# A change to a kernel

A Trainium2 kernel in raw Bass. Each change is traced through the code before it is run; then its result is given, and at the end why.

## The inputs

From the reference program:

~~~python
kernel_name = 'mk_gnn_resnorm_d1_gnn_r8_a45830'
_drawn_inputs = setup_inputs
def setup_inputs(seed: int=0):
    np.random.seed(seed)
    _w = jnp.asarray
    def _rec_inputs():
        import jax
        import jax.numpy as jnp
        _gk = jax.random.key(seed)
        x = -0.000202 + 1 * jax.random.normal(jax.random.fold_in(_gk, 1), (6250, 128), jnp.float32)
        src = jax.random.randint(jax.random.fold_in(_gk, 2), (200000,), 0, 6250, jnp.int32)
        dst = jax.random.randint(jax.random.fold_in(_gk, 3), (200000,), 0, 6250, jnp.int32)
        _o = jnp.argsort(dst, stable=True)
        src = src[_o]
        dst = dst[_o]
        edge_type_3 = jax.random.randint(jax.random.fold_in(_gk, 12), (200000,), 0, 3, jnp.int32)
        return (x, src, dst, edge_type_3)
    x, src, dst, edge_type_3 = _rec_inputs()
    def _L0_gnn_setup():
        import jax, jax.numpy as jnp
        import numpy as np
        N_NODES = 6250
        N_EDGES = 37500
        INPUT_DIM = 128
        HIDDEN_DIM = 256
        NUM_HEADS = 8
        HEAD_DIM = HIDDEN_DIM // NUM_HEADS
        NUM_EDGE_TYPES = 3
        key = jax.random.key(seed)
        ks = jax.random.split(key, 12)
        s_in = 1.0 / np.sqrt(INPUT_DIM)
        s_hid = 1.0 / np.sqrt(HIDDEN_DIM)
        return {'node_features': jax.random.normal(ks[0], (N_NODES, INPUT_DIM), jnp.float32), 'edges': jax.random.randint(ks[1], (N_EDGES, 2), 0, N_NODES), 'edge_types': jax.random.randint(ks[2], (N_EDGES,), 0, NUM_EDGE_TYPES), 'Wq': jax.random.normal(ks[3], (HIDDEN_DIM, INPUT_DIM), jnp.float32) * s_in, 'bq': jax.random.normal(ks[4], (HIDDEN_DIM,), jnp.float32) * s_in, 'Wk': jax.random.normal(ks[5], (HIDDEN_DIM, INPUT_DIM), jnp.float32) * s_in, 'bk': jax.random.normal(ks[6], (HIDDEN_DIM,), jnp.float32) * s_in, 'Wv': jax.random.normal(ks[7], (HIDDEN_DIM, INPUT_DIM), jnp.float32) * s_in, 'bv': jax.random.normal(ks[8], (HIDDEN_DIM,), jnp.float32) * s_in, 'edge_emb': jax.random.normal(ks[9], (NUM_EDGE_TYPES, HIDDEN_DIM), jnp.float32), 'Wo': jax.random.normal(ks[10], (INPUT_DIM, HIDDEN_DIM), jnp.float32) * s_hid, 'bo': jax.random.normal(ks[11], (INPUT_DIM,), jnp.float32) * s_hid}
    _L0_gnn_all = _L0_gnn_setup()
    _L0_gnn_in = {k: v for k, v in _L0_gnn_all.items() if k in ('Wq', 'bq', 'Wk', 'bk', 'Wv', 'bv', 'edge_emb', 'Wo', 'bo')}
    del _L0_gnn_all
    return {'x': x, 'src': src, 'dst': dst, 'edge_type_3': edge_type_3, 'L0_gnn_Wq': _L0_gnn_in['Wq'], 'L0_gnn_bq': _L0_gnn_in['bq'], 'L0_gnn_Wk': _L0_gnn_in['Wk'], 'L0_gnn_bk': _L0_gnn_in['bk'], 'L0_gnn_Wv': _L0_gnn_in['Wv'], 'L0_gnn_bv': _L0_gnn_in['bv'], 'L0_gnn_edge_emb': _L0_gnn_in['edge_emb'], 'L0_gnn_Wo': _L0_gnn_in['Wo'], 'L0_gnn_bo': _L0_gnn_in['bo']}
def setup_inputs(seed=0):
    import zlib
    import numpy as np
    out = dict(_drawn_inputs(seed))
    spreads = {}
    factors = {'L0_gnn_bq': 5.462, 'L0_gnn_bk': 5.102}
    for name, (base, spread) in spreads.items():
        noise = np.random.default_rng([zlib.crc32(name.encode()), seed]).standard_normal(out[name].shape)
        drawn = base * np.exp(spread * noise) if base else spread * noise
        out[name] = jnp.asarray(drawn.astype(out[name].dtype))
    for name, factor in factors.items():
        out[name] = (out[name] * factor).astype(out[name].dtype)
    return out
~~~

## The kernel

This version passes the check below. Parts that the changes do not touch are left out, as marked.

~~~python
import numpy as np
import concourse.bass as bass
from concourse import mybir
from contextlib import ExitStack
FP32 = mybir.dt.float32
BF16 = mybir.dt.bfloat16
I32 = mybir.dt.int32
U32 = mybir.dt.uint32
ALU = mybir.AluOpType
ACT = mybir.ActivationFunctionType
AX = mybir.AxisListType
P = 128
N = 6250
E = 200000
D = 128
HD = 256
H = 8
DH = HD // H
# ... lines 19 to 22 left out
SCALE = 1.0 / float(np.sqrt(np.float32(DH)))
GT = 8
# ... lines 25 to 27 left out
HI = NT + 1
PADKEY = NT * P + P - 1
KCOLS = KINDS * NT
SLOTS = 8
BLOCKS = (E + (SLOTS - 1) * N) // SLOTS
NS = -(-BLOCKS // P)
TPS = SLOTS
SUP = P * SLOTS
BT = 4
RB = 8
BPT = 4
TROWS = N + P
def build(nc, x, src, dst, kind, wq, bq, wk, bk, wv, bv, emb, wo, bo, out):
    with ExitStack() as ctx:
        def sb(name, shape, dt=FP32, c=ctx):
            return c.enter_context(nc.sbuf_tensor(name, shape, dt))
        def sem(name):
            return ctx.enter_context(nc.semaphore(name))
# ... lines 46 to 48 left out
        rec = nc.dram_tensor("rec", [NS * SUP, 2], I32).ap()
        sums = nc.dram_tensor("sums", [TROWS, HD], FP32).ap()
        ident = sb("ident", [P, P])
        below = sb("below", [P, P])
        above = sb("above", [P, P])
        iota_row_i = sb("iota_row_i", [P, KCOLS], I32)
        iota_row = sb("iota_row", [P, KCOLS], BF16)
        part_i = sb("part_i", [P, 1], I32)
# ... lines 57 to 59 left out
        own = sb("own", [P, BPT])
        trash = sb("trash", [P, 1])
        wot = sb("wot", [P, 2, D])
        perm = sb("perm", [P, P])
# ... lines 64 to 72 left out
        DCH = sem("DCH")
        pass_sp, pass_pool, pass_pe = sem("pass_sp"), sem("pass_pool"), sem("pass_pe")
        with ExitStack() as c0:
# ... lines 76 to 86 left out
            pw = c0.enter_context(nc.psum_tensor("pw", [P, 1024], FP32))
            px = c0.enter_context(nc.psum_tensor("px", [P, 2, 512], FP32))
            pq = c0.enter_context(nc.psum_tensor("pq", [P, 2, 2, 512], FP32))
            HALF = 3 * HD // 2
# ... lines 91 to 197 left out
                def link(ins):
                    chain[0] += 1
                    ins.then_inc(DCH, 1)
                    dve.wait_ge(DCH, chain[0])
# ... lines 202 to 237 left out
        with ExitStack() as c1:
# ... lines 239 to 253 left out
            pt = c1.enter_context(nc.psum_tensor("pt", [P, 2, 512], FP32))
            hist = c1.enter_context(nc.psum_tensor("hist", [P, 512], FP32))
# ... lines 256 to 272 left out
            def _(pe):
# ... lines 274 to 284 left out
                def count(g, par):
                    pe.wait_ge(onehots, g + 1)
                    for k in range(GT):
                        last = pe.matmul(hist[:, 0:KCOLS], oh_lo[:, par, k, :], oh_kh[:, par, k, :],
# ... lines 289 to 296 left out
            def _(dve):
                chain = [0]
                def link(ins):
                    chain[0] += 1
                    ins.then_inc(DCH, 1)
                    dve.wait_ge(DCH, chain[0])
# ... lines 303 to 329 left out
                def onehot(g, par, first):
# ... lines 331 to 335 left out
                    for k in range(GT):
                        dve.tensor_scalar(oh_lo[:, par, k, :], iota_row[:, 0:P], win[:, par, 0, k:k + 1], None, ALU.is_equal)
                        last = dve.tensor_scalar(oh_kh[:, par, k, :], iota_row[:, :], win[:, par, 1, k:k + 1], None, ALU.is_equal)
# ... lines 339 to 362 left out
        with ExitStack() as c2:
# ... lines 364 to 385 left out
            block = c2.enter_context(nc.Block())
            @block.sync
            def _(sp):
                def load(g, par, first):
                    if not first:
                        sp.wait_ge(krow_read, g - 1)
                        sp.sem_inc(pass_sp, 1)
                    sp.dma_start(krow[:, par, :], key_rows[bass.ds(g * GT, GT), :].rearrange("t e -> (t e)")
                                 .unsqueeze(0).to_broadcast([P, GT * P])).then_inc(krow_in[par], 16)
# ... lines 395 to 447 left out
            def _(dve):
                chain = [0]
                def link(ins):
                    chain[0] += 1
                    ins.then_inc(DCH, 1)
                    dve.wait_ge(DCH, chain[0])
                def step(g, par, do_oh, do_sel, gs=None, early=False):
                    q = 1 - par
                    if do_oh:
                        for n, a in enumerate((key_c, dst_c, lo_c, hi_c)):
                            last = dve.tensor_copy(win2[:, par, n, :], a[:, bass.ds(g * GT, GT)])
                        link(last)
                        dve.wait_ge(krow_in[par], 16 * (g // 2 + 1) if isinstance(g, int) else 8 * (g - par) + 16)
                        link(dve.tensor_scalar(lrow[:, :], krow[:, par, :], P - 1, None, ALU.bitwise_and))
                    for k in range(GT):
                        if do_oh:
                            dve.tensor_scalar(oh_e[:, par, k, :], iota_row[:, 0:P], win2[:, par, 2, k:k + 1], None, ALU.is_equal)
                            dve.tensor_scalar(oh_h[:, par, k, :], iota_row[:, 0:HI], win2[:, par, 3, k:k + 1], None, ALU.is_equal)
                            last = dve.tensor_scalar(oh_t[:, par, k, :], lrow[:, k * P:(k + 1) * P], part_f[:, 0:1], None, ALU.is_equal)
                            if k == GT - 1:
                                last.then_inc(ohs, 1)
                            last = dve.scalar_tensor_tensor(junk[:, k, :], krow[:, par, k * P:(k + 1) * P], win2[:, par, 0, k:k + 1],
                                                            below[:, :], ALU.is_equal, ALU.mult, accum_out=within[:, par, k:k + 1])
                            if k == GT - 1:
                                last.then_inc(krow_read, 1)
                        if do_sel:
                            dve.wait_ge(looked, gs * GT + k + 1)
                            last = dve.scalar_tensor_tensor(junk_s[:, k, :], iota_row[:, 0:HI], win2[:, q, 3, k:k + 1],
                                                            look[:, k % 4, 0:HI], ALU.is_equal, ALU.mult,
                                                            accum_out=base[:, q, k:k + 1])
                            last.then_inc(selected, 1)
                    if do_sel:
                        dve.wait_ge(selected, gs * GT + GT)
                        link(dve.tensor_tensor(sl[:, :], base[:, q, :], within[:, q, :], ALU.add))
                        if not early:
                            dve.wait_ge(scattered[q], (GT * 16) * (gs // 2) if isinstance(gs, int) else (GT * 8) * (gs - q))
                        link(dve.tensor_copy(sli[:, 0, :], sl[:, :]))
                        link(dve.tensor_scalar(sli[:, 1, :], sli[:, 0, :], 31, 3, ALU.bitwise_and, ALU.logical_shift_left))
                        link(dve.tensor_scalar(sli[:, 2, :], sli[:, 0, :], 5, 7, ALU.logical_shift_right, ALU.bitwise_and))
                        link(dve.tensor_scalar(sli[:, 3, :], sli[:, 0, :], 8, 8, ALU.logical_shift_right, ALU.logical_shift_left))
# ... lines 488 to 490 left out
                        link(dve.tensor_tensor(place[:, q, :], sli[:, 1, :], sli[:, 3, :], ALU.bitwise_or))
                        dve.tensor_copy(junk_p[:, :], sl[:, 0:1]).then_inc(placed, 1)
                    dve.sem_clear(DCH)
                    chain[0] = 0
                step(0, 0, True, False)
                step(1, 1, True, True, 0, True)
                step(2, 0, True, True, 1, True)
                step(3, 1, True, True, 2)
                with dve.Fori(2, GROUPS // 2) as i:
                    for par in range(2):
                        step(2 * i + par, par, True, True, 2 * i + par - 1)
                step(GROUPS, 0, False, True, GROUPS - 1)
        with ExitStack() as c3:
            slot_rec = sb("slot_rec", [P, 4, TPS, 2], I32, c3)
            blk_src = sb("blk_src", [P, 4, 1], I32, c3)
            src_f = sb("src_f", [P, 2, 1], FP32, c3)
            qg = sb("qg", [P, 2, HD], FP32, c3)
            qt = sb("qt", [P, TPS, H * BPT], FP32, c3)
            qd = sb("qd", [P, 2, TPS, 4, H * BPT], FP32, c3)
# ... lines 510 to 520 stand in the diff
            mt = sb("mt", [P, 2, HD], FP32, c3)
            same = sb("same", [P, 4, P], FP32, c3)
            src_b = sb("src_b", [P, 1], FP32, c3)
            early_n = sb("early_n", [P, 1], FP32, c3)
            keep = sb("keep", [P, 2], FP32, c3)
            junk3 = sb("junk3", [P, P], FP32, c3)
            row_f = sb("row_f", [P, 1], FP32, c3)
            row_i = sb("row_i", [P, 4, 1], I32, c3)
# ... lines 529 to 536 stand in the diff
            added, kv_clear, late_clear = sem("added"), sem("kv_clear"), sem("late_clear")
            q_turned, q_spread, k_turned, scored = sem("q_turned"), sem("q_spread"), sem("k_turned"), sem("scored")
# ... lines 539 to 553 stand in the diff
                return n * (s // ring + 1) if isinstance(s, int) else n // ring * (s - k) + n
            @block.sync
            def _(sp):
                def load(s, k):
                    if not has(s, 0):
                        return
                    if has(s, 4):
                        sp.wait_ge(k_turned, 2 * s - 6)
                        sp.sem_inc(pass_sp, 1)
                    sp.dma_start(slot_rec[:, k, :, :].rearrange("p j f -> p (j f)"),
                                 rec[bass.ds(s * SUP, SUP), :].rearrange("(p j) f -> p (j f)", p=P)).then_inc(rec_in[k], 16)
                    view = rec[bass.ds(s * SUP, SUP), 1].rearrange("(q b o j) -> q b o j", q=4, b=BPT, o=SLOTS)[:, :, 0, :]
                    with nc.allow_non_contiguous_dma(reason="one source a block"):
# ... lines 567 to 577 stand in the diff
                    par = k % 2
                    if has(s, 0):
                        gp.wait_ge(rec_in[k], uses(s, k, 4, 80))
                        gp.sem_inc(pass_pool, 1)
                        if has(s, 2):
                            gp.wait_ge(q_turned, s - 1)
                            gp.sem_inc(pass_pool, 1)
                        gp.indirect_dma_start(out=qg[:, par, :], out_offset=None, in_=q_tab,
                                              in_offset=bass.IndirectOffsetOnAxis(ap=blk_src[:, k, :].bitcast(U32), axis=0),
                                              bounds_check=N - 1, oob_is_err=False).then_inc(q_in[par], 16)
                        for b in range(2):
                            r = 2 * k + b
                            if has(s, 4):
                                gp.wait_ge(valued, 2 * s + b - 7)
                                gp.sem_inc(pass_pool, 1)
                            for i in range(BT):
                                gp.indirect_dma_start(out=kv[:, r, i, :], out_offset=None, in_=kv_tab,
                                                      in_offset=bass.IndirectOffsetOnAxis(
                                                          ap=slot_rec[:, k, BT * b + i, 0:1].bitcast(U32), axis=0),
                                                      bounds_check=N - 1, oob_is_err=False).then_inc(kv_in[r], 16)
                    if has(s, ADD_LAG):
                        d = s - ADD_LAG
                        gp.wait_ge(summed_copied, d + 1)
                        gp.sem_inc(pass_pool, 1)
                        if has(d, 1):
                            gp.wait_ge(added, 16 * d)
                            gp.sem_inc(pass_pool, 1)
                        gp.indirect_dma_start(out=sums, out_offset=bass.IndirectOffsetOnAxis(
                                                  ap=row_i[:, (k - ADD_LAG) % 4, :].bitcast(U32), axis=0),
                                              in_=summed[:, (k - ADD_LAG) % 2, :], in_offset=None, bounds_check=TROWS - 1,
                                              oob_is_err=True, compute_op=ALU.add).then_inc(added, 16)
                gp.wait_ge(kv_clear, 1)
                gp.sem_inc(pass_pool, 1)
                for s in range(2):
                    body(s, s)
# ... lines 613 to 632 stand in the diff
                    for half in range(2):
                        act.wait_ge(weighed, 2 * n + half + 1)
                        t = slice(2 * half, 2 * half + 2)
                        for q in range(4):
                            r = slice(32 * q, 32 * q + 32)
                            last = act.activation(ad[r, b, 2 * H * half:2 * H * (half + 1), q, :],
                                                  at[r, b, t, :, :].rearrange("p i g c -> p (i g) c"), ACT.Copy)
                        last.then_inc(spread, 1)
# ... lines 641 to 672 stand in the diff
                    n = 2 * s + b
                    if b == 0:
# ... lines 675 to 681 stand in the diff
                    last.then_inc(scored, 1)
                def values(s, k, b):
                    n = 2 * s + b
                    if b == 0 and has(s, 2):
                        pe.wait_ge(m_turned, s - 1)
                    for half in range(2):
                        pe.wait_ge(spread, 2 * n + half + 1)
                        pe.sem_inc(pass_pe, 1)
                        for g in range(H):
                            for i in range(2 * half, 2 * half + 2):
                                last = pe.matmul(po[32 * i:32 * i + 32, k % 2, P * b:P * b + P],
                                                 kv[:, 2 * k + b, i, HD + g * DH:HD + (g + 1) * DH],
# ... lines 694 to 724 stand in the diff
                def tick(ins):
                    chain[0] += 1
                    ins.then_inc(DCH, 1)
                    return chain[0]
                def link(ins):
                    dve.wait_ge(DCH, tick(ins))
# ... lines 731 to 737 stand in the diff
                    dve.wait_ge(kv_in[r], uses(s, k, 4, 64))
# ... lines 739 to 857 stand in the diff
            sq = kv[:, :, :, :].rearrange("p a b c -> p (a b c)")[:, 0:NT * D].rearrange("p (t d) -> p t d", d=D)
            ms = sb("ms", [P, RING, HD], FP32, c4)
            mst = sb("mst", [P, 2, HD], FP32, c4)
            stat = sb("stat", [P, 3, NT], FP32, c4)
            pt4 = c4.enter_context(nc.psum_tensor("pt4", [P, 2, 512], FP32))
            py4 = c4.enter_context(nc.psum_tensor("py4", [P, 2, 512], FP32))
            x_all, steps, squared, rooted, y_out = sem("x_all"), sem("steps"), sem("squared"), sem("rooted"), sem("y_out")
            centred, cleared, varied = sem("centred"), sem("cleared"), sem("varied")
            ms_in = [sem(f"ms_in{i}") for i in range(RING)]
            ms_turned, mst_copied, out_done, x_added = sem("ms_turned"), sem("mst_copied"), sem("out_done"), sem("x_added")
            block = c4.enter_context(nc.Block())
            @block.sync
            def _(sp):
                def load(t, r):
                    sp.dma_start(ms[:, r, :], sums[bass.ds(t * P, P), :]).then_inc(ms_in[r], 16)
                for r in range(RING):
                    load(r, r)
                sp.wait_ge(cleared, 1)
                sp.dma_start(xs[:, 0:NT - 1, :], x[0:(NT - 1) * P, :].rearrange("(t p) d -> p t d", p=P)).then_inc(x_all, 16)
                sp.dma_start(xs[0:TAIL, NT - 1, :], x[(NT - 1) * P:N, :]).then_inc(x_all, 16)
                with sp.Fori(1, NT // RING) as i:
                    for r in range(RING):
                        sp.wait_ge(ms_turned, RING * i + r - 3)
                        sp.sem_inc(pass_sp, 1)
                        load(RING * i + r, r)
                sp.wait_ge(ms_turned, NT - RING)
                load(NT - 1, 0)
                sp.wait_ge(steps, 1)
                sp.dma_start(out[0:(NT - 1) * P, :].rearrange("(t p) d -> p t d", p=P), xs[:, 0:NT - 1, :]).then_inc(y_out, 16)
                sp.dma_start(out[(NT - 1) * P:N, :], xs[0:TAIL, NT - 1, :]).then_inc(y_out, 16)
                sp.wait_ge(y_out, 32)
            @block.tensor
            def _(pe):
                def tile(t, r, uses_r, first):
                    k = r % 2
                    pe.wait_ge(ms_in[r], 16 * uses_r)
                    for c in range(2):
                        last = pe.transpose(pt4[:, k, c * P:(c + 1) * P], ms[:, r, c * P:(c + 1) * P], ident[:, :])
                    last.then_inc(ms_turned, 1)
# ... lines 897 to 899 left out
                    for c in range(2):
                        last = pe.matmul(py4[:, k, 0:D], mst[:, k, c * P:(c + 1) * P], wot[:, c, :], start=(c == 0), stop=(c == 1))
                    last.then_inc(out_done, 1)
# ... lines 903 to 909 left out
            def _(act):
                def tile(t, k, first):
# ... lines 912 to 914 left out
                    act.activation(mst[:, k, :], pt4[:, k, 0:HD], ACT.Copy).then_inc(mst_copied, 1)
# ... lines 916 to 926 left out
            def _(dve):
                chain = [0]
                def link(ins):
                    chain[0] += 1
                    ins.then_inc(DCH, 1)
                    dve.wait_ge(DCH, chain[0])
# ... lines 933 to 936 left out
                for k in range(KINDS):
                    for t in range(NT):
                        last = dve.scalar_tensor_tensor(xs[:, t, :], kindw[:, k, :], counts[:, k, t:t + 1], xs[:, t, :], ALU.mult, ALU.add)
                    link(last)
                def add(t, k):
# ... lines 942 to 975 left out
~~~

## The check

Each version is built for the chip and then run in the instruction-level simulator with its race detector on. The run must end, and the outputs must be finite and agree with the reference within bounds. A version can fail by a data race, a semaphore race, a deadlock, NaN or inf, wrong values, a read of memory that it has not written, or a refusal by the build. The simulator fills memory that was never written with NaN and refuses most reads of bytes that still belong to an earlier tile. The race detector takes semaphore waits and drains, with what follows from them, as order. Queue order serves between TensorE's matmuls and transposes, except in the row-tile case below; on another engine it does not order a compute instruction's write after an earlier compute instruction's read, whatever the distance. It also counts as data races, when nothing orders them, two engines on one PSUM bank and 32-partition quadrant, reads included; two matmuls from different row tiles of one tiling mode into one bank and quadrant; and two Pool instructions in which different Q7 cores both read or both write the same 16 partitions, the cores being counted from each operand's start partition. A wait on an engine's compute instruction covers its earlier compute instructions. Most reads of SBUF or PSUM bytes last written under another tensor's name are refused, padding included.

## Change 1, to the kernel above

~~~diff
--- before.py
+++ after.py
@@ -510,11 +510,15 @@
             valid = sb("valid", [P, TPS], FP32, c3)
             mask = sb("mask", [P, 2, TPS, BPT], FP32, c3)
             kt = sb("kt", [P, 2, BT * HD], FP32, c3)
-            sc = sb("sc", [P, BT * HD], FP32, c3)
-            se = sb("se", [P, BT, H, H], FP32, c3)
-            ex = sb("ex", [P, BT, H, H], FP32, c3)
-            mx = sb("mx", [P, BT, H], FP32, c3)
-            den = sb("den", [P, BT, H], FP32, c3)
+            group_i = sb("group_i", [P, 2], I32, c3)
+            group_f = sb("group_f", [P, 2], FP32, c3)
+            take = sb("take", [P, BPT], FP32, c3)
+            gather_h = sb("gather_h", [P, BT, P], FP32, c3)
+            own_sc = sb("own_sc", [P, 2, BT * HD], FP32, c3)
+            se = sb("se", [P, 2, H, BT * H], FP32, c3)
+            ex = sb("ex", [P, 2, H, BT * H], FP32, c3)
+            mx = sb("mx", [P, BT * H], FP32, c3)
+            den = sb("den", [P, BT * H], FP32, c3)
             rm = sb("rm", [P, BT, H, BPT], FP32, c3)
             at = sb("at", [P, 2, BT, H, H * BPT], FP32, c3)
             ad = sb("ad", [P, 2, BT * H, 4, H * BPT], FP32, c3)
@@ -529,8 +533,10 @@
             summed = sb("summed", [P, 2, HD], FP32, c3)
             ps = c3.enter_context(nc.psum_tensor("ps", [P, 2, BT * HD], FP32))
             po = c3.enter_context(nc.psum_tensor("po", [P, 2, 512], FP32))
-            prow = c3.enter_context(nc.psum_tensor("prow", [P, 512], FP32))
-            psum_b = c3.enter_context(nc.psum_tensor("psum_b", [P, 512], FP32))
+            pt = c3.enter_context(nc.psum_tensor("pgat", [P, 512], FP32))
+            pmix = c3.enter_context(nc.psum_tensor("pmix", [P, 512], FP32))
+            psum_b = pmix[:, 0:HD]
+            prow, pcol = pmix[:, HD:HD + P], pmix[:, HD + P:HD + P + 1]
             rec_in = [sem(f"rec_in{i}") for i in range(4)]
             q_in = [sem("q_in0"), sem("q_in1")]
             kv_in = [sem(f"kv_in{i}") for i in range(RB)]
@@ -539,15 +545,16 @@
             shifted, exped, weighed, spread, valued = sem("shifted"), sem("exped"), sem("weighed"), sem("spread"), sem("valued")
             src_floated, src_rowed, same_built = sem("src_floated"), sem("src_rowed"), sem("same_built")
             m_turned, blocks_summed, summed_copied = sem("m_turned"), sem("blocks_summed"), sem("summed_copied")
+            picked_act, picked_dve, gathered, t_turned = sem("picked_act"), sem("picked_dve"), sem("gathered"), sem("t_turned")
             ADD_LAG = 6
             block = c3.enter_context(nc.Block())
-            def supertiles(body, first, last, peel=4):
-                for s in range(first, peel):
-                    body(s, s % 4)
-                return peel // 4, (NS - 1) // 4
-            def rest(body, last):
-                for s in range((NS - 1) // 4 * 4, last):
-                    body(s, s % 4)
+            PEEL = 8
+            LOOPS = (PEEL // 4, (NS - 2) // 4)
+            TAIL_S = LOOPS[1] * 4
+            def pick(eng_op, b, block):
+                def view(a):
+                    return a[:, b, :].rearrange("p (m b o) -> p m b o", b=BPT, o=SLOTS)[:, :, block, :]
+                return eng_op(view(own_sc), view(ps), take[:, block:block + 1])
             def has(s, lag):
                 return not isinstance(s, int) or 0 <= s - lag < NS
             def uses(s, k, ring, n):
@@ -567,11 +574,13 @@
                         for q in range(4):
                             sp.dma_start(blk_src[32 * q:32 * q + 32, k, :],
                                          view[q].rearrange("b j -> j b").unsqueeze(2)).then_inc(rec_in[k], 16)
-                lo, hi = supertiles(load, 0, NS)
-                with sp.Fori(lo, hi) as i:
+                for s in range(PEEL):
+                    load(s, s % 4)
+                with sp.Fori(*LOOPS) as i:
                     for k in range(4):
                         load(4 * i + k, k)
-                rest(load, NS)
+                for s in range(TAIL_S, NS):
+                    load(s, s % 4)
             @block.gpsimd
             def _(gp):
                 def body(s, k):
@@ -613,20 +622,30 @@
                 gp.memset(kv[:, 4:, :, :].rearrange("p a b c -> p (a b c)"), 0.0).then_inc(late_clear, 1)
                 gp.wait_ge(late_clear, 1)
                 gp.sem_inc(pass_pool, 1)
-                lo, hi = supertiles(body, 2, NS + ADD_LAG, 8)
-                with gp.Fori(lo, hi) as i:
+                for s in range(2, PEEL):
+                    body(s, s % 4)
+                with gp.Fori(*LOOPS) as i:
                     for k in range(4):
                         body(4 * i + k, k)
-                rest(body, NS + ADD_LAG)
+                for s in range(TAIL_S, NS + ADD_LAG):
+                    body(s, s % 4)
                 gp.wait_ge(added, 16 * NS)
             @block.scalar
             def _(act):
-                def exp(n):
+                def pick_two(s, b):
+                    n = 2 * s + b
+                    act.wait_ge(scored, n + 2)
+                    if not isinstance(n, int) or n >= 1:
+                        act.wait_ge(gathered, n)
+                    for block in range(2):
+                        last = pick(lambda o, i, t: act.activation(o, i, ACT.Copy, scale=t), 1 - b, block)
+                    last.then_inc(picked_act, 1)
+                def exp(n, b):
                     act.wait_ge(shifted, n + 1)
-                    if not isinstance(n, int) or n >= 1:
-                        act.wait_ge(weighed, 2 * n)
-                    act.activation(ex[:, :, :, :].rearrange("p a g h -> p (a g h)"),
-                                   se[:, :, :, :].rearrange("p a g h -> p (a g h)"), ACT.Exp, scale=SCALE).then_inc(exped, 1)
+                    if not isinstance(n, int) or n >= 2:
+                        act.wait_ge(weighed, 2 * n - 2)
+                    act.activation(ex[:, b, :, :].rearrange("p g c -> p (g c)"),
+                                   se[:, b, :, :].rearrange("p g c -> p (g c)"), ACT.Exp, scale=SCALE).then_inc(exped, 1)
                 def spread_at(n, b):
                     if not isinstance(n, int) or n >= 2:
                         act.wait_ge(valued, n - 1)
@@ -641,32 +660,33 @@
                 act.wait_ge(kv_clear, 2)
                 def body(s, k):
                     par = k % 2
+                    if has(s, 0):
+                        pick_two(s, 0)
                     if has(s, 1):
                         spread_at(2 * s - 2, 0)
+                    if has(s, 0):
+                        exp(2 * s, 0)
                     if has(s, -1):
-                        act.wait_ge(q_turned, s + 2)
-                        if has(s, 1):
-                            act.wait_ge(scored, 2 * s)
+                        pick_two(s, 1)
+                    if has(s, -2):
+                        act.wait_ge(q_turned, s + 3)
+                        if has(s, 0):
+                            act.wait_ge(scored, 2 * s + 2)
                         for q in range(4):
                             r = slice(32 * q, 32 * q + 32)
-                            last = act.activation(qd[r, 1 - par, :, q, :], qt[r, :, :], ACT.Copy)
+                            last = act.activation(qd[r, par, :, q, :], qt[r, :, :], ACT.Copy)
                         last.then_inc(q_spread, 1)
-                    if has(s, 3):
-                        act.wait_ge(blocks_summed, s - 2)
-                        if has(s, 5):
-                            act.wait_ge(added, 16 * (s - 4))
-                        act.activation(summed[:, 1 - par, :], psum_b[:, 0:HD], ACT.Copy).then_inc(summed_copied, 1)
-                    if has(s, 0):
-                        exp(2 * s)
                     if has(s, 1):
                         spread_at(2 * s - 1, 1)
                     if has(s, 0):
-                        exp(2 * s + 1)
-                lo, hi = supertiles(body, -1, NS + 3, 8)
-                with act.Fori(lo, hi) as i:
+                        exp(2 * s + 1, 1)
+                for s in range(-2, PEEL):
+                    body(s, s % 4)
+                with act.Fori(*LOOPS) as i:
                     for k in range(4):
                         body(4 * i + k, k)
-                rest(body, NS + 3)
+                for s in range(TAIL_S, NS + 1):
+                    body(s, s % 4)
             @block.tensor
             def _(pe):
                 def scores(s, par, b):
@@ -675,7 +695,8 @@
                         pe.wait_ge(q_spread, s + 1)
                     pe.wait_ge(k_turned, n + 1)
                     if not isinstance(n, int) or n >= 2:
-                        pe.wait_ge(shifted, n - 1)
+                        pe.wait_ge(picked_act, n - 1)
+                        pe.wait_ge(picked_dve, n - 1)
                     for i in range(BT):
                         last = pe.matmul(ps[:, b, i * HD:(i + 1) * HD], qd[:, par, BT * b + i, :, :].rearrange("p q c -> p (q c)"),
                                          kt[:, b, i * HD:(i + 1) * HD], start=True, stop=True)
@@ -694,31 +715,48 @@
                                                  ad[:, b, H * i + g, :, :].rearrange("p q c -> p (q c)"),
                                                  start=(g == 0), stop=(g == H - 1), tile_position=(0, 32 * i))
                     last.then_inc(valued, 1)
+                def gather(n, b):
+                    pe.wait_ge(picked_act, n + 1)
+                    pe.wait_ge(picked_dve, n + 1)
+                    if not isinstance(n, int) or n >= 1:
+                        pe.wait_ge(t_turned, n)
+                    for i in range(BT):
+                        last = pe.matmul(pt[:, 0:HD], gather_h[:, i, :], own_sc[:, b, i * HD:(i + 1) * HD],
+                                         start=(i == 0), stop=(i == BT - 1))
+                    last.then_inc(gathered, 1)
                 def body(s, k):
                     par = k % 2
                     if has(s, 0):
                         scores(s, par, 0)
-                    if has(s, 3):
-                        pe.wait_ge(m_turned, s - 2)
-                        if has(s, 4):
-                            pe.wait_ge(summed_copied, s - 3)
-                        pe.matmul(psum_b[:, 0:HD], same[:, (k - 3) % 4, :], mt[:, 1 - par, :], start=True, stop=True).then_inc(blocks_summed, 1)
+                    if has(s, 4):
+                        pe.wait_ge(m_turned, s - 3)
+                    if has(s, 5):
+                        pe.wait_ge(summed_copied, s - 4)
+                    if has(s, 2):
+                        pe.wait_ge(same_built, s - 1)
+                    if has(s, 4):
+                        pe.matmul(psum_b, same[:, k, :], mt[:, par, :], start=True, stop=True).then_inc(blocks_summed, 1)
+                    if has(s, 1):
+                        pe.wait_ge(src_floated, s)
+                        pe.matmul(prow, src_f[:, 1 - par, :].to_broadcast([P, P]), perm[:, :], start=True, stop=True)
+                        pe.matmul(pcol, perm[:, :], src_f[:, 1 - par, :], start=True, stop=True).then_inc(src_rowed, 1)
+                    if has(s, 2):
+                        values(s - 2, (k - 2) % 4, 0)
+                    if has(s, 1):
+                        gather(2 * s - 1, 1)
+                    if has(s, 0):
+                        scores(s, par, 1)
                     if has(s, 2):
                         values(s - 2, (k - 2) % 4, 1)
                     if has(s, 0):
-                        scores(s, par, 1)
-                        pe.wait_ge(src_floated, s + 1)
-                        if has(s, 1):
-                            pe.wait_ge(same_built, s)
-                        pe.matmul(prow[:, 0:P], src_f[:, par, :].to_broadcast([P, P]), perm[:, :], start=True, stop=True)
-                        pe.matmul(prow[:, P:P + 1], perm[:, :], src_f[:, par, :], start=True, stop=True).then_inc(src_rowed, 1)
-                    if has(s, 1):
-                        values(s - 1, (k - 1) % 4, 0)
-                lo, hi = supertiles(body, 0, NS + 3)
-                with pe.Fori(lo, hi) as i:
+                        gather(2 * s, 0)
+                for s in range(PEEL):
+                    body(s, s % 4)
+                with pe.Fori(*LOOPS) as i:
                     for k in range(4):
                         body(4 * i + k, k)
-                rest(body, NS + 3)
+                for s in range(TAIL_S, NS + 4):
+                    body(s, s % 4)
             @block.vector
             def _(dve):
                 chain = [0]
@@ -731,7 +769,18 @@
                 dve.memset(qg[:, :, :], 0.0)
                 dve.memset(kv[:, 0:4, :, :].rearrange("p a b c -> p (a b c)"), 0.0).then_inc(kv_clear, 1)
                 dve.memset(qd[:, :, :, :, :].rearrange("p a j q c -> p (a j q c)"), 0.0)
+                dve.tensor_scalar(group_i[:, 0:1], part_i[:, :], 2, None, ALU.logical_shift_right)
+                link(dve.tensor_scalar(group_i[:, 1:2], part_i[:, :], BPT - 1, None, ALU.bitwise_and))
+                link(dve.tensor_copy(group_f[:, :], group_i[:, :]))
+                dve.tensor_scalar(take[:, :], iota_row[:, 0:BPT], group_f[:, 1:2], None, ALU.is_equal)
+                link(dve.memset(gather_h[:, :, :].rearrange("p i c -> p (i c)"), 0.0))
+                for i in range(BT):
+                    last = dve.tensor_scalar(gather_h[:, i, :].rearrange("p (q i h) -> p q i h", q=4, i=BT)[:, :, i, :],
+                                             iota_row[:, 0:4 * H].rearrange("p (q h) -> p q h", q=4), group_f[:, 0:1], None, ALU.is_equal)
+                link(last)
                 dve.memset(ad[:, :, :, :, :].rearrange("p a j q c -> p (a j q c)"), 0.0).then_inc(kv_clear, 1)
+                dve.sem_clear(DCH)
+                chain[0] = 0
                 def turn_k(s, k, b):
                     r = 2 * k + b
                     n = 2 * s + b
@@ -739,119 +788,124 @@
                     if not isinstance(n, int) or n >= 2:
                         dve.wait_ge(scored, n - 1)
                     dve.transpose(kt[:, b, :].rearrange("p (i c) -> p i c", i=BT), kv[:, r, :, 0:HD]).then_inc(k_turned, 1)
-                def select_and_weigh(s, par, b):
+                def turn_q(s, par):
+                    dve.wait_ge(q_in[par], uses(s, par, 2, 16))
+                    if has(s, 1):
+                        dve.wait_ge(q_spread, s)
+                    dve.transpose(qt[:, :, :].rearrange("p j (h b) -> p h j b", h=H),
+                                  qg[:, par, :].rearrange("p (h j b) -> p h j b", h=H, j=TPS)).then_inc(q_turned, 1)
+                def period(s, k, b):
+                    par = k % 2
                     n = 2 * s + b
-                    new = has(s, 0)
+                    now = has(s, 0)
                     old = has(s, 1) if b == 0 else has(s, 0)
-                    old_par = par if b == 1 else 1 - par
-                    v = sc[:, :].rearrange("p (m b) -> p m b", b=BPT)
-                    f = se[:, :, :, :].rearrange("p a g h -> p (a g h)")
-                    def select(k):
-                        if k == 0:
-                            return tick(dve.tensor_scalar(f, v[:, :, 0], own[:, 0:1], None, ALU.mult))
-                        return tick(dve.scalar_tensor_tensor(f, v[:, :, k], own[:, k:k + 1], f, ALU.mult, ALU.add))
+                    new = has(s, 0) if b == 0 else has(s, -1)
+                    w_par = par if b == 1 else 1 - par
+                    ahead = (k + 1) % 4
                     def attention(i):
                         return dve.tensor_tensor(at[:, 1 - b, i, :, :].rearrange("p g (h b) -> p g h b", h=H),
-                                                 ex[:, i, :, :].unsqueeze(3).to_broadcast([P, H, H, BPT]),
+                                                 ex[:, 1 - b, :, H * i:H * i + H].unsqueeze(3).to_broadcast([P, H, H, BPT]),
                                                  rm[:, i, :, :].unsqueeze(1).to_broadcast([P, H, H, BPT]), ALU.mult)
+                    if b == 1 and has(s, -2):
+                        turn_q(s + 2, par)
+                    if now:
+                        dve.wait_ge(gathered, n + 1)
+                        dve.transpose(se[:, b, :, :].rearrange("p g c -> p (g c)"), pt[:, 0:HD]).then_inc(t_turned, 1)
                     if new:
-                        dve.wait_ge(scored, n + 1)
-                        turned = tick(dve.transpose(sc[:, :], ps[:, b, :]))
+                        dve.wait_ge(scored, n + 2)
+                        for block in range(2, BPT):
+                            last = pick(lambda o, i, t: dve.tensor_scalar(o, i, t, None, ALU.mult), 1 - b, block)
+                        last.then_inc(picked_dve, 1)
+                    if now:
+                        dve.wait_ge(t_turned, n + 1)
+                        most = tick(dve.tensor_reduce(mx[:, :], se[:, b, :, :].rearrange("p g c -> p c g"), AX.X, ALU.max))
                     if old:
                         dve.wait_ge(exped, n)
-                        summed_up = tick(dve.tensor_reduce(den[:, :, :], ex[:, :, :, :].rearrange("p a g h -> p a h g"), AX.X, ALU.add))
-                    if new:
-                        dve.wait_ge(DCH, turned)
-                        chosen = select(0)
+                        summed_up = tick(dve.tensor_reduce(den[:, :], ex[:, 1 - b, :, :].rearrange("p g c -> p c g"), AX.X, ALU.add))
+                    if now:
+                        dve.wait_ge(DCH, most)
+                        dve.tensor_tensor(se[:, b, :, :], se[:, b, :, :], mx[:, :].unsqueeze(1).to_broadcast([P, H, BT * H]),
+                                          ALU.subtract).then_inc(shifted, 1)
                     if old:
                         dve.wait_ge(DCH, summed_up)
-                        inverted = tick(dve.reciprocal(den[:, :, :], den[:, :, :]))
-                    if new:
-                        dve.wait_ge(DCH, chosen)
-                        chosen = select(1)
+                        inverted = tick(dve.reciprocal(den[:, :], den[:, :]))
+                    if b == 0 and has(s, -1):
+                        if has(s, 1):
+                            dve.wait_ge(src_rowed, s)
+                        dve.tensor_copy(src_f[:, 1 - par, :], blk_src[:, ahead, :]).then_inc(src_floated, 1)
+                        valid_set = tick(dve.tensor_scalar(valid[:, :], slot_rec[:, ahead, :, 0], float(N), None, ALU.is_lt))
+                    if b == 1 and now:
+                        dve.wait_ge(src_rowed, s + 1)
+                        if has(s, 4):
+                            dve.wait_ge(blocks_summed, s - 3)
+                        column = tick(dve.tensor_copy(src_b[:, :], pcol))
                     if old:
                         dve.wait_ge(DCH, inverted)
-                        weights = tick(dve.tensor_tensor(rm[:, :, :, :], den[:, :, :].unsqueeze(3).to_broadcast([P, BT, H, BPT]),
-                                                         mask[:, old_par, BT * (1 - b):BT * (1 - b) + BT, :].unsqueeze(2)
+                        weights = tick(dve.tensor_tensor(rm[:, :, :, :],
+                                                         den[:, :].rearrange("p (i h) -> p i h", h=H).unsqueeze(3).to_broadcast([P, BT, H, BPT]),
+                                                         mask[:, w_par, BT * (1 - b):BT * (1 - b) + BT, :].unsqueeze(2)
                                                          .to_broadcast([P, BT, H, BPT]), ALU.mult))
-                    if new:
-                        dve.wait_ge(DCH, chosen)
-                        chosen = select(2)
+                    if b == 0 and has(s, -1):
+                        dve.wait_ge(DCH, valid_set)
+                        tick(dve.tensor_tensor(mask[:, 1 - par, :, :], valid[:, :].unsqueeze(2).to_broadcast([P, TPS, BPT]),
+                                               own[:, :].unsqueeze(1).to_broadcast([P, TPS, BPT]), ALU.mult))
+                    if b == 0 and has(s, -1):
+                        turn_k(s + 1, ahead, 1)
+                    if b == 1 and has(s, -2):
+                        turn_k(s + 2, (k + 2) % 4, 0)
+                    if b == 1 and now:
+                        dve.wait_ge(DCH, column)
+                        dve.tensor_scalar(same[:, k, :], prow, src_b[:, :], None, ALU.is_equal)
+                        dve.tensor_scalar(keep[:, 1:2], src_b[:, :], float(N), None, ALU.is_lt)
+                        dve.tensor_tensor(row_f[:, :], src_b[:, :], trash[:, :], ALU.subtract)
+                        earlier = tick(dve.scalar_tensor_tensor(junk3[:, :], prow, src_b[:, :], below[:, :], ALU.is_equal,
+                                                                ALU.mult, accum_out=early_n[:, :]))
                     if old:
                         dve.wait_ge(DCH, weights)
                         if not isinstance(n, int) or n >= 3:
                             dve.wait_ge(spread, 2 * n - 4)
                         attention(0)
-                    if new:
-                        dve.wait_ge(DCH, chosen)
-                        chosen = select(3)
+                    if b == 1 and now:
+                        dve.wait_ge(DCH, earlier)
+                        kept = tick(dve.scalar_tensor_tensor(keep[:, 0:1], early_n[:, :], 0.0, keep[:, 1:2], ALU.is_equal, ALU.mult))
                     if old:
                         attention(1).then_inc(weighed, 1)
-                    if new:
-                        dve.wait_ge(DCH, chosen)
-                        most = tick(dve.tensor_reduce(mx[:, :, :], se[:, :, :, :].rearrange("p a g h -> p a h g"), AX.X, ALU.max))
+                    if b == 1 and now:
+                        dve.wait_ge(DCH, kept)
+                        row = tick(dve.scalar_tensor_tensor(row_f[:, :], row_f[:, :], keep[:, 0:1], trash[:, :], ALU.mult, ALU.add))
                     if old:
                         attention(2)
-                    if new:
-                        dve.wait_ge(DCH, most)
-                        dve.tensor_tensor(se[:, :, :, :], se[:, :, :, :], mx[:, :, :].unsqueeze(2).to_broadcast([P, BT, H, H]),
-                                          ALU.subtract).then_inc(shifted, 1)
-                    if old:
                         attention(3).then_inc(weighed, 1)
-                def build_same(s, k):
-                    dve.wait_ge(src_rowed, s + 1)
-                    if has(s, 4):
-                        dve.wait_ge(blocks_summed, s - 3)
-                    link(dve.tensor_copy(src_b[:, :], prow[:, P:P + 1]))
-                    dve.tensor_scalar(same[:, k, :], prow[:, 0:P], src_b[:, :], None, ALU.is_equal)
-                    dve.tensor_scalar(keep[:, 1:2], src_b[:, :], float(N), None, ALU.is_lt)
-                    dve.tensor_tensor(row_f[:, :], src_b[:, :], trash[:, :], ALU.subtract)
-                    link(dve.scalar_tensor_tensor(junk3[:, :], prow[:, 0:P], src_b[:, :], below[:, :], ALU.is_equal,
-                                                  ALU.mult, accum_out=early_n[:, :]))
-                    link(dve.scalar_tensor_tensor(keep[:, 0:1], early_n[:, :], 0.0, keep[:, 1:2], ALU.is_equal, ALU.mult))
-                    link(dve.scalar_tensor_tensor(row_f[:, :], row_f[:, :], keep[:, 0:1], trash[:, :], ALU.mult, ALU.add))
-                    if has(s, 4):
-                        dve.wait_ge(added, 16 * (s - 3))
-                    dve.tensor_copy(row_i[:, k, :], row_f[:, :]).then_inc(same_built, 1)
-                def body(s, k):
-                    par = k % 2
-                    ahead = (k + 1) % 4
-                    if has(s, -1):
-                        dve.wait_ge(q_in[1 - par], uses(s + 1, 1 - par, 2, 16))
-                        if has(s, 0):
-                            dve.wait_ge(q_spread, s + 1)
-                        dve.transpose(qt[:, :, :].rearrange("p j (h b) -> p h j b", h=H),
-                                      qg[:, 1 - par, :].rearrange("p (h j b) -> p h j b", h=H, j=TPS)).then_inc(q_turned, 1)
-                        if has(s, 1):
-                            dve.wait_ge(src_rowed, s)
-                        dve.tensor_copy(src_f[:, 1 - par, :], blk_src[:, ahead, :]).then_inc(src_floated, 1)
-                        valid_set = tick(dve.tensor_scalar(valid[:, :], slot_rec[:, ahead, :, 0], float(N), None, ALU.is_lt))
-                    select_and_weigh(s, par, 0)
-                    if has(s, -1):
-                        dve.wait_ge(DCH, valid_set)
-                        tick(dve.tensor_tensor(mask[:, 1 - par, :, :], valid[:, :].unsqueeze(2).to_broadcast([P, TPS, BPT]),
-                                               own[:, :].unsqueeze(1).to_broadcast([P, TPS, BPT]), ALU.mult))
-                        turn_k(s + 1, ahead, 0)
-                    if has(s, 2):
+                    if b == 1 and now:
+                        dve.wait_ge(DCH, row)
+                        if has(s, 4):
+                            dve.wait_ge(added, 16 * (s - 3))
+                        dve.tensor_copy(row_i[:, k, :], row_f[:, :]).then_inc(same_built, 1)
+                    if b == 0 and has(s, 2):
                         dve.wait_ge(valued, 2 * s - 2)
                         if has(s, 4):
                             dve.wait_ge(blocks_summed, s - 3)
                         dve.transpose(mt[:, par, :], po[:, par, 0:HD].rearrange("p (r h b) -> p h r b", r=TPS, h=H))\
                            .then_inc(m_turned, 1)
-                    select_and_weigh(s, par, 1)
-                    if has(s, -1):
-                        turn_k(s + 1, ahead, 1)
-                    if has(s, 0):
-                        build_same(s, k)
+                    if b == 1 and has(s, 3):
+                        dve.wait_ge(blocks_summed, s - 2)
+                        if has(s, 5):
+                            dve.wait_ge(added, 16 * (s - 4))
+                        dve.tensor_copy(summed[:, 1 - par, :], psum_b).then_inc(summed_copied, 1)
+                def body(s, k):
+                    period(s, k, 0)
+                    period(s, k, 1)
                     if chain[0]:
                         dve.wait_ge(DCH, chain[0])
-                    dve.sem_clear(DCH)
-                    chain[0] = 0
-                lo, hi = supertiles(body, -1, NS + 2)
-                with dve.Fori(lo, hi) as i:
+                        dve.sem_clear(DCH)
+                        chain[0] = 0
+                for s in range(-2, PEEL):
+                    body(s, s % 4)
+                with dve.Fori(*LOOPS) as i:
                     for k in range(4):
                         body(4 * i + k, k)
-                rest(body, NS + 2)
+                for s in range(TAIL_S, NS + 3):
+                    body(s, s % 4)
         with ExitStack() as c4:
             RING = 4
             xs = sb("xs", [P, NT, D], FP32, c4)
~~~

### Trace

1. Inventory, in diff order.
 - SBUF: `sc` goes; `group_i`, `group_f`, `take`, `gather_h`, `own_sc` come; `se`, `ex`, `mx`, `den` are reshaped, the first two with two slots.
 - PSUM: `prow` and `psum_b` become slices of one tensor `pmix`; a new `pgat` (Python name `pt`) appears.
 - Semaphores `picked_act`, `picked_dve`, `gathered`, `t_turned` are new; `supertiles`/`rest` become `PEEL`, `LOOPS`, `TAIL_S`; `pick` is new.
 - Sync and Pool: loop bounds only.
 - ScalarE: `pick_two` is new, `exp` is slotted, `qd` is spread a supertile earlier, the `summed` copy leaves.
 - TensorE: `scores` waits on the picks, `gather` is new, the body is reordered.
 - VectorE: setup of `take` and `gather_h`; `period` replaces `select_and_weigh` and `build_same`.

2. PSUM space. `ps` is [P, 2, 1024] fp32, 8192 bytes or four banks; `po` takes two, `pgat` one, `pmix` one. That is eight of eight. `psum_b`, `prow` and `pcol` use columns 0-255, 256-383 and 384, inside one bank. SBUF grows by about 8 KiB net (`own_sc` 8 KiB against `sc` 4 KiB, `gather_h` 2 KiB, `se` and `ex` doubled); the total cannot be formed from the printed lines.

3. Loop bounds. BLOCKS = 243750 // 8 = 30468, so NS = 239. `LOOPS` = (2, 59) and `TAIL_S` = 236. The symbolic trips cover s = 8 to 235; the furthest lookahead is s + 2 = 237, below 239. Closed by `(NS - 2) // 4`.

4. Arithmetic of the new selection. A `ps` partition is (q, h, b) = 32q + 4h + b and its column is (i, g, b, o). `take[:, block]` is 1 where p & 3 equals block, so `own_sc` keeps a partition's own block and zeros the rest. `gather_h` sets output column 32q + 8i + h where p >> 2 equals 8q + h, so `pt` row (q, i, h) sums over b. The 32x32 transpose gives `se[32q + (b, o), g, (i, h)]`, which matches `p g c -> p c g` and the `attention` slice `H * i:H * i + H`. The values come out as before.

5. Setup ordering. `link(dve.memset(gather_h...))` completes after `take`, and `link(last)` completes the scatter of ones. The `sem_clear(DCH)` that follows has no outstanding increment before it, since the `ad` memset counts on `kv_clear`. At s = -2 no tick is issued, so `if chain[0]` skips the clear. ScalarE reads `take` only after `scored`, which follows `k_turned`, which VectorE raises after the links.

6. `pmix` sharing between TensorE and VectorE. Body s of TensorE waits `same_built` at s - 1 before it writes block sum s - 4 and the row of s - 1. VectorE's `same_built` at s - 1 follows its `prow` reads for s - 2. Its `summed` read in period (s, 1) takes sum s - 3, written in TensorE body s + 1, and the earlier `src_rowed` wait at s + 1 covers that whole body. The next write, body s + 2, waits `summed_copied` at s - 2. At s = 3 this reads: body 5 waits `summed_copied` 1, raised by sum 0's copy. At the tail s = NS, TensorE body NS + 1 writes no row, so nothing is left uncovered.

7. Start-up: does the first score arrive? VectorE period (-2, 1) does `turn_q(0)` and `turn_k(0, 0)`; ScalarE body(-2) waits `q_turned` 1 and raises `q_spread` to 1; TensorE `scores(0, 0, 0)` waits `q_spread` 1 and `k_turned` 1, then raises `scored` to 1. No cycle is met here.

8. Who reads `ps` after that? ScalarE body(-1) runs `pick_two(-1, 1)`: n = -1, `act.wait_ge(scored, n + 2)` is `scored` 1, and the `gathered` wait is skipped. It reads `view(ps)` with slot 1 - b = 0, blocks 0 and 1. VectorE period (-1, 1) has `now` false and `new` true: `dve.wait_ge(scored, n + 2)` is `scored` 1 also, then it reads `ps` slot 0, blocks 2 and 3.

9. Do those reads share a bank? The view is `p (m b o)` with m = 32, b = 4, o = 8: each block takes 8 of every 32 columns over all 1024. So each instruction covers both banks of the slot and all 128 partitions. The blocks are disjoint columns, but the Trainium skill's PSUM page states that a ScalarE read with a VectorE read on one bank and quadrant collides even at disjoint columns, and the check counts reads.

10. Is there an order between the two? ScalarE raises `picked_act` at the end; its only printed waiters are `scores` and `gather` on TensorE. VectorE raises `picked_dve`, which ScalarE never waits on. In period (-1, 1) VectorE's earlier wait is `turn_q(1)`'s `q_spread` 1, raised by ScalarE in body(-2), before the pick. ScalarE's pick waits on nothing VectorE raises after its own pick. The two reads are released by the same increment of `scored`, with no edge either way.

11. Does a later trip gain an order? Take period (4, 0), n = 8. VectorE waits `gathered` 9; `gather(8)` waited `picked_act` 9, which is the pick of score 8. The pick now made is score 9, raising `picked_act` to 10. ScalarE waits `scored` 10 and `gathered` 8. So the order reaches the previous pick only; the pair stays unordered in loop and tail.

12. Remaining places. `own_sc` reuse: ScalarE waits `gathered` n and VectorE `gathered` n + 1, both covering gather n - 1. `ps` reuse waits on both pick counts at n - 1. `ex` reuse waits `weighed` 2n - 2, which follows the attention reads of n - 2. `pt` is rewritten after `t_turned` n. These hold.

13. Forecast: the certain fault, on every schedule, is the unordered ScalarE and VectorE reads of the same `ps` banks, first at score 0. Nothing in steps 2 to 7 stops the kernel earlier. The race detector should report a PSUM bank conflict.

Verdict before the run: it fails with a data race (chance of passing: 5 in 100).

### Result

The version failed with a data race.

~~~text
PsumBankConflict: PSUM bank conflict (core 0): Activation READ(ps) and the earlier DVE READ(ps) both use PSUM bank 0, partitions 0-31, and nothing orders them: the earlier instruction is DVE instruction #14498 and engine Activation is only synchronized with DVE instructions through #14491.
Prior Instruction I-5257 : DVE TensorScalarPtr out=[dt.float32@own_sc_set+24:[[2048, 128], [32, 32], [1, 8]]] in=[dt.float32@ps_set+24:[[2048, 128], [32, 32], [1, 8]], dt.float32@take_set+3:[[4, 128], [1, 1]]] op0=AluOpType.mult reverse0=False op1=AluOpType.bypass reverse1=False apply_transpose=False is_tensor_scalar_addr=False is_scalar_tensor_tensor=False is_tensor_tensor_scan=False negate_second_output=False  update:S[picked_dve]++1
Current Instruction I-2707 : ACT Activation wait:S[scored]>=1 out=[dt.float32@own_sc_set:[[2048, 128], [32, 32], [1, 8]]] in=[dt.float32@ps_set:[[2048, 128], [32, 32], [1, 8]], 0, dt.float32@take_set:[[4, 128], [1, 1]], 0] func=ActivationFunctionType.Copy 
  Fi
~~~

## Trying a fix

Steps 8 to 10 found this: `picked_dve` pick I-5257 and ACT pick I-2707, released by `scored` 1, both read `ps` bank 0, partitions 0-31, unordered. A repair can order each score's pair; the VectorE side can wait on `picked_act`, which ScalarE raises without needing that VectorE pick.

~~~diff
--- before.py
+++ after.py
@@ -814,4 +814,5 @@
                     if new:
                         dve.wait_ge(scored, n + 2)
+                        dve.wait_ge(picked_act, n + 2)
                         for block in range(2, BPT):
                             last = pick(lambda o, i, t: dve.tensor_scalar(o, i, t, None, ALU.mult), 1 - b, block)
~~~

Score n + 1 raises `picked_act` to n + 2, so both VectorE picks follow both ScalarE picks; the next ScalarE pick of that slot already follows `picked_dve` through `scores`. The new risk is a deadlock, but ScalarE's pick precedes `exp(n)` and needs only `shifted` and `weighed` counts from earlier periods. No space is added. A fault hidden behind the first remains possible, chiefly in `pmix` or the rotated loops. Chance of passing: 76 in 100.

The patched version failed with a data race.

~~~text
RaceCondition: Single-core race (core 0)
WRITE(mask) without proper synchronization with prior op READ(mask) which is DVE instruction #14540, but this WRITE is only synchronized with DVE instructions through #14539.
Prior Instruction I-5341 : DVE TensorTensor wait:S[DCH]>=3 out=[dt.float32@rm_set:[[128, 128], [1, 128]]] in=[dt.float32@den_set:[[32, 128], [1, 32], [0, 4]], dt.float32@mask_set+16:[[64, 128], [4, 4], [0, 8], [1, 4]]] op=AluOpType.mult  update:S[DCH]++1
Current Instruction I-5343 : DVE TensorTensor wait:S[DCH]>=4 out=[dt.float32@mask_set:[[64, 128], [1, 32]]] in=[dt.float32@valid_set:[[8, 128], [1, 8], [0, 4]], dt.float32@own_set:[[4, 128], [0, 8], [1, 4]]] op=AluOpType.mult  update:S[DCH]++1
~~~

### A second try, on top of the first

The `ps` conflict no longer shows; the message names another fault that it hid. In `period(1, 0)` the ticks are `most` 1, `summed_up` 2, `inverted` 3, `valid_set` 4 and `weights` 5. I-5341 is `weights`: it waits for 3 and reads `mask` slot `w_par` = `1 - par` = 0 at offset 16, the second half of supertile 0. I-5343 writes that same slot for supertile 2 and waits only for `valid_set` 4, so it covers VectorE up to #14539, not the read #14540. VectorE queue order does not order a write after an earlier read. The change set this off by putting `weights` before the `mask` write in one period with no wait between. A repair can wait for `weights` wherever `old` holds. Other rewritten buffers, among them `den`, `rm`, `mx`, `valid`, `row_f` and `keep`, have a wait between that covers the last read.

~~~diff
--- before.py
+++ after.py
@@ -849,4 +849,6 @@
                     if b == 0 and has(s, -1):
                         dve.wait_ge(DCH, valid_set)
+                        if old:
+                            dve.wait_ge(DCH, weights)
                         tick(dve.tensor_tensor(mask[:, 1 - par, :, :], valid[:, :].unsqueeze(2).to_broadcast([P, TPS, BPT]),
                                                own[:, :].unsqueeze(1).to_broadcast([P, TPS, BPT]), ALU.mult))
~~~

The `mask` write now follows tick `weights`, which covers the read in every trip where `old` holds; at s = -1 and s = 0 there is no such read. The tick is raised by the instruction just ahead, which needs nothing later, so no cycle can form. No space or count changes. What remains is the risk of a further fault hidden until now, in the tail or in the left-out lines. Chance of passing: 80 in 100.

The patched version passed the check.

The run confirms the second cause: the `mask` race is gone, and with both patches the check passes (no chip run). Each patch orders the pair that its message reports unordered; that a chip would go wrong without the second is not shown. The two picks of one score no longer overlap, and the kept `scored` wait is implied. The `mask` write could instead follow the later wait for `weights`. The first try's "needs only `shifted` and `weighed` counts" is false: the pick also waits on `scored` and `gathered`. "No wait between" is false: the `valid_set` wait stands there.

## Why change 1 failed

The rule for the first fault stands in the check and in the Trainium skill's PSUM page: a ScalarE read and a VectorE read on one bank and quadrant collide even at disjoint columns. That page reports error 1004 and mostly wrong read data, so a chip would be harmed whenever the reads overlap (not run). Before the change only VectorE read `ps`, through `dve.transpose(sc[:, :], ps[:, b, :])`.

The second fault rests on the check's rule that VectorE's queue does not order a write after an earlier read. Before the change the `mask` write came after the whole of `select_and_weigh(s, par, 0)`, whose wait for `weights` ahead of `attention(0)` ordered it. `period` moved the write ahead of that wait.

The trace in hindsight. The forecast was right about the first report. Steps 8 to 10 decided it. The trace missed the second fault: step 12 goes through the remaining reuses and leaves `mask` out.

Step 6 is false in "covers that whole body": `src_rowed` is raised before the `values`, `gather` and `scores(s, par, 1)` of that TensorE body, so the wait covers only what precedes it, which includes the `pmix` matmuls. The order of `pmix` still holds.

The other counts recompute: NS 239, `LOOPS` (2, 59), eight banks, and at n = 8 `gathered` 9 against `picked_act` 10.

The patched version leaves the shared `pmix`, the start-up, the loop bounds and the reuse waits as they were, so its pass settles these for the check. It also settles that SBUF has room; that total rested on left-out lines.

To carry over. When work on one PSUM tensor is divided between ScalarE and VectorE, work out which banks each strided view spans: disjoint columns within one bank and quadrant do not separate two reads, while a split at the 512-column fp32 bank boundary, different quadrants or a wait between them does. When VectorE instructions are reordered, check for each write which wait covers the last read of the same slot, since a wait for an earlier tick does not.
